# A change to a kernel

A Trainium2 kernel in raw Bass. Each change is traced through the code before it is run; then its result is given, and at the end why.

## The inputs

The reference program's inputs, by name, type and shape:

~~~text
x: float32 [32, 128, 256]
ctx_1024: float32 [32, 128, 256]
mask_BxS2_ik0: int32 [32, 128]
g_xattn: float32 [2]
g_ffn: float32 [2]
L0_xattn_W_Q: float32 [256, 256]
L0_xattn_b_Q: float32 [256]
L0_xattn_W_K: float32 [256, 256]
L0_xattn_b_K: float32 [256]
L0_xattn_W_V: float32 [256, 256]
L0_xattn_b_V: float32 [256]
L0_xattn_W_O: float32 [256, 256]
L0_xattn_b_O: float32 [256]
L0_ffn_router_w: float32 [256, 8]
L0_ffn_router_b: float32 [8]
L0_ffn_W1: float32 [8, 256, 1024]
L0_ffn_b1: float32 [8, 1024]
L0_ffn_W2: float32 [8, 1024, 256]
L0_ffn_b2: float32 [8, 256]
L1_xattn_Wq: float32 [256, 256]
L1_xattn_Wk: float32 [256, 256]
L1_xattn_Wv: float32 [256, 256]
L1_ffn_router_w: float32 [8, 256]
L1_ffn_w_gate: float32 [8, 512, 256]
L1_ffn_w_up: float32 [8, 512, 256]
L1_ffn_w_down: float32 [8, 256, 512]
~~~

## The kernel

This version passes the check below. Parts that the changes do not touch are left out, as marked.

~~~python
from contextlib import ExitStack
import numpy as np
import concourse.bass as bass
from concourse import mybir
F32 = mybir.dt.float32
F32R = mybir.dt.float32r
I32 = mybir.dt.int32
U32 = mybir.dt.uint32
ACT = mybir.ActivationFunctionType
ALU = mybir.AluOpType
AX = mybir.AxisListType
B, S, D, NH, DK = 32, 128, 256, 16, 16
T = B * S
E = 8
F0, F1 = 1024, 512
G = 4
NG = B // G
TS = 256
REG = T + TS
NT = (2 * T - E) // TS + E
ROW = D + 1
W0N = 2 * F0 + 8 * D + 8
W1N = 2 * 2 * F1 + 4 * D
EPS = 1e-5
JIT = 0.02
MAGIC = 0x5F3759DF
NEG_L, NEG_R = 320000.0, 3125.0
NPB, NPT = 3, 3
SHIFT = ((0, 0, 0, 0), (0, 0, 0, 0))
C_ID, C_UT, C_ONE, C_CAUS = 0, 128, 256, 384
C_IOTA = 512
C_REG = C_IOTA + 32
C_LT = C_REG + 32
C_TILE = C_LT + 64
C_TOK = C_TILE + NT - E
C_PAD = C_TOK + 2 * B
NC_ = C_PAD + ROW
def constants():
# ... lines 39 to 44 left out
    c[:, C_IOTA:C_IOTA + 32] = np.tile(np.arange(E), G)
    c[:, C_REG:C_REG + 32] = np.tile(np.arange(E) * REG, G)
# ... lines 47 to 53 left out
class Mark:
    def __init__(self, sem, keys, step=1):
        self.sem, self.step, self.n = sem, step, 0
        self.keys = [k if isinstance(k, tuple) else (k,) for k in keys]
        self.value = {k: (i + 1) * step for i, k in enumerate(self.keys)}
    def __getitem__(self, key):
        return self.sem, self.value[key if isinstance(key, tuple) else (key,)]
    def __call__(self, *key):
        assert self.keys[self.n] == key, (self.sem.name, key, self.keys[self.n])
        self.n += 1
        return self.sem, self.step
class Chain:
    def __init__(self, sem):
        self.sem, self.n = sem, 0
    def up(self):
        self.n += 1
        return self.sem, 1
    @property
    def now(self):
        return self.sem, self.n
class Once:
    def __init__(self, eng):
        self.eng, self.been = eng, {}
    def wait_ge(self, sem, n):
        if n > self.been.get(sem.name, 0):
            self.eng.wait_ge(sem, n)
            self.been[sem.name] = n
class Part:
    def __init__(self, g, lo, hi):
        self.g, self.lo, self.hi, self.n, self.key = g, lo, hi, hi - lo, (g, lo)
        self.js, self.bs = slice(lo, hi), slice(g * G + lo, g * G + hi)
        self.e0 = 16 * g + 4 * hi + 8
        late = g == NG - 1
        self.lt = (self.e0 + 4, self.e0 + 5)
        self.e1 = self.e0 + 6
        (self.max, self.index, self.sel, self.gates, self.exp, self.gates2, self.rk, self.rank, self.rows, self.scatter) = (
            self.e1 + k for k in ((1, 1, 1, 1, 1, 2, 2, 3, 3, 3) if late else (1, 2, 2, 3, 3, 4, 3, 4, 5, 6)))
PARTS = [Part(g, 0, G) for g in range(NG - 1)] + [Part(NG - 1, 0, G - 1), Part(NG - 1, G - 1, G)]
NU = 4 * B
FIRST, LAST = -21, 147
X0, Q0, K0, V0 = (6, 7), (8, 9), (0, 2), (10, 11)
def grp(s, k):
    g, m = divmod(s - k + 16, 16)
    return g if m == 0 and 0 <= g < NG else None
def bat(s, k):
    b, m = divmod(s - k, 4)
    return b if m == 0 and 0 <= b < B else None
def program(nc, A):
    ctx = ExitStack()
    with ctx:
        def sb(name, shape, dt=F32):
            return ctx.enter_context(nc.sbuf_tensor(name, shape, dt))
        def mark(name, keys, step=1):
            return Mark(ctx.enter_context(nc.semaphore(name)), keys, step)
        def chain(name):
            return Chain(ctx.enter_context(nc.semaphore(name)))
        xs_d = [nc.dram_tensor(n, (E * REG, ROW), F32, kind="Internal").ap() for n in ("xs_scr", "xs1_scr")]
        ys_d = [nc.dram_tensor(n, (2 * T, D), F32, kind="Internal").ap() for n in ("ys_scr", "ys1_scr")]
        cst = sb("cst", [128, NC_])
        X = sb("X", [128, B, D])
        KXR = sb("KXR", [128, 2 * 4096], F32R)
        PTR = sb("PTR", [128, 4096], F32R)
        VA = sb("VA", [128, 3, 2, NH, 17])
        WR = sb("WR", [128, 4, 2, 2, D], F32R)
        QR = sb("QR", [128, 2, 2, 2, 512], F32R)
# ... lines 119 to 121 left out
        XR = sb("XR", [128, 2, G, ROW])
        OT = sb("OT", [128, 2, 2, 2, 128], F32R)
        U4 = sb("U4", [128, 4 * ROW + 4 * D + 4])
        MK = sb("MK", [128, 2, G, 128], F32R)
        IR = sb("IR", [128, 128], F32R)
        rw = sb("rw", [128, 2, 2, E])
        rb = sb("rb", [128, E])
        bqk = sb("bqk", [128, 3, 2])
# ... lines 130 to 140 left out
        LG = sb("LG", [128, G, E])
# ... lines 142 to 144 left out
        MM = sb("MM", [128, 2, G, E])
        SEL = sb("SEL", [128, G, E])
        rt = sb("rt", [128, 8, G, E])
        RK = sb("RK", [128, 2, G, E])
        PX = sb("PX", [128, G, E])
        PM = sb("PM", [128, 2, G, E])
        PF = sb("PF", [128, 2, G])
        PI = sb("PI", [128, 2, 2, G], I32)
        GA = sb("GA", [128, 2, 2, B])
        GT = sb("GT", [128, 2, 2, B])
        CR = sb("CR", [128, B + 1, E])
# ... lines 156 to 162 left out
        KX = KXR[:, :].rearrange("p (r z m h k) -> p r z m h k", r=2, z=2, m=2, h=8)
        KXF = KXR[:, :].bitcast(F32).rearrange("p (r n) -> p r n", r=2)
        XS = QR[:, 0, :, 0, :]
        WH = KXR[:, 0:4096]
        WL = KXR[:, 4096:8192]
        HS = [v.rearrange("p (z f n) -> p z f n", z=2, f=8) for v in (PTR[:, 0:4096], WR[:, :, :, :, :].rearrange("p w z t n -> p (w z t n)"))]
        XT = PTR[:, 0:2048].rearrange("p (z t n) -> p z t n", z=2, t=2)
        CT = PTR[:, 2048:4096].rearrange("p (z t n) -> p z t n", z=2, t=2)
        XRf = XR[:, :, :, :].rearrange("p k g d -> p (k g d)")
        b2s = XRf[:, 6 * D:8 * D].rearrange("p (r d) -> p r d", r=2)
        WS = XRf[:, 0:8 * D].rearrange("p (w t n) -> p w t n", w=4, t=2)
        KT = U1[:, 0:4096].bitcast(F32R).rearrange("p (r b z m k) -> p r b z m k", r=2, b=G, z=2, m=2)
        LT = U2[:, 0:1024].rearrange("p (t n) -> p t n", t=2)
        XN = U2[:, 1024:2048].rearrange("p (g d) -> p g d", g=G)
        XR2 = U2[:, 2048:2048 + 2 * G * ROW].rearrange("p (k g d) -> p k g d", k=2, g=G)
        CX = U2[:, 2048:4096].rearrange("p (r t n) -> p r t n", r=2, t=2)
        PB = U3[:, 0:1536].rearrange("p (r h k) -> p r h k", r=3, h=4)
        PT = U3[:, 1536:3072].rearrange("p (r h k) -> p r h k", r=3, h=4)
        MI = U3[:, 3072:3584].bitcast(I32).rearrange("p (g k) -> p g k", g=G)
        MF = U3[:, 3584:4096].rearrange("p (g k) -> p g k", g=G)
        HB = U3[:, 0:4096].rearrange("p (r f n) -> p r f n", r=2, f=8)
        YF = [u[:, i * 2048:(i + 1) * 2048].rearrange("p (k g d) -> p k g d", k=2, g=G) for u in (U1, U2, U3) for i in range(2)]
        YL = U4[:, 0:8 * D].rearrange("p (r k d) -> p r k d", r=4, k=2)
        ON = U4[:, 4 * D:6 * D].rearrange("p (r d) -> p r d", r=2)
        xt = U4[:, 0:4 * ROW].rearrange("p (r a d) -> p r a d", r=2, a=2)
        yo = U4[:, 4 * ROW:4 * ROW + 4 * D].rearrange("p (r a d) -> p r a d", r=2, a=2)
        PS = [ctx.enter_context(nc.psum_tensor(f"ps{i}", [128, 512], F32)) for i in range(8)]
        SB_, PTB, OB, BK, BO_, HBK, YB, XB = PS[0:3], PS[3:5], PS[5], PS[6], PS[7], PS[0:4], PS[4:6], PS[6:8]
        ident = cst[:, C_ID:C_ID + 128]
        oview = A["out"].rearrange("b s d -> s b d")
        xin = A["x"].rearrange("b s d -> s b d")
        def xr(g):
            return XR if g < NG - 1 else XR2
        LL = range(2)
# ... lines 197 to 228 left out
        m_s, m_t, m_av = (mark(n, units) for n in ("m_s", "m_t", "m_av"))
        m_xt, m_q, m_k, m_v = (mark(n, gt2) for n in ("m_xt", "m_q", "m_k", "m_v"))
        m_ot, m_op = mark("m_ot", range(B)), mark("m_op", range(B))
        m_lt, m_lg, m_rk = mark("m_lt", prt2), mark("m_lg", prts), mark("m_rk", prts)
        v_mx, a_p, a_pt = (mark(n, units) for n in ("v_mx", "a_p", "a_pt"))
        a_xt, v_xt, a_q, v_q, a_k, v_k, a_v = (mark(n, gt2) for n in ("a_xt", "v_xt", "a_q", "v_q", "a_k", "v_k", "a_v"))
# ... lines 235 to 242 left out
        v_rs2, a_xr, p_tok, v_lg, v_sel, v_ga1, a_gx, v_ga, v_rk, v_pi = (
            mark(n, prts) for n in ("v_rs2", "a_xr", "p_tok", "v_lg", "v_sel", "v_ga1", "a_gx", "v_ga", "v_rk", "v_pi"))
        v_xr = mark("v_xr", prts)
        a_lt = mark("a_lt", prt2)
# ... lines 247 to 257 left out
        v_c, p_c = chain("v_c"), chain("p_c")
        def w_cols(L, wb, n):
            nf, o2 = NFs[L], (2 * F0, 4 * F1)[L]
            if n < 2:
                fw = (F0, F1)[L] // 2
                return wb[:, 0:o2].rearrange("p (q f) -> p q f", q=o2 // (2 * fw))[:, :, n * fw:(n + 1) * fw]
            half = nf * D // 2
            return wb[:, o2 + (n - 2) * half:o2 + (n - 1) * half]
        def w_raw(L, n):
            if n < 2:
                return U1[:, n * 1024:(n + 1) * 1024].rearrange("p (q f) -> p q f", q=(2, 4)[L])
            return U1[:, n * 1024:n * 1024 + NFs[L] * D // 2]
        def uses_bk(L):
            out = []
            for s in range(FIRST, LAST):
                for name, at, empty in (("xt", X0, v_xt), ("q", Q0, v_q), ("k", K0, v_k), ("v", V0, a_v)):
                    for n in range(2):
                        if (g := grp(s, at[n])) is not None:
                            out.append(((name, g, n), empty[L, g, n]))
                for p in PARTS:
                    for t in range(2):
                        if s == p.lt[t]:
                            out.append((("lt", p.key, t), a_lt[(L,) + p.key + (t,)]))
                    if s == p.e1:
                        out.append((("lg", p.key), v_lg[(L,) + p.key]))
                    if s == p.rk:
                        out.append((("rk", p.key), v_rk[(L,) + p.key]))
            return out
        before = {}
        for L in LL:
            uses = uses_bk(L)
            for (_, empty), (use, _) in zip(uses, uses[1:]):
                before[(L,) + use] = empty
        def bank_free(w, *use):
            if use in before:
                w.wait_ge(*before[use])
        def banks_out(w, L):
            w.wait_ge(*a_p[L, NU - 1])
            w.wait_ge(*a_pt[L, NU - 1])
            w.wait_ge(*v_on[L, B - 1])
            w.wait_ge(*a_v[L, NG - 1, 1])
            w.wait_ge(*v_rk[(L,) + PARTS[-1].key])
            if L == 0:
                w.wait_ge(*v_xup[0, B - 1])
        def experts_out(w, L):
            w.wait_ge(*m_dn[L, NT - 1, 1])
            w.wait_ge(*m_y[L][L, NT - 1, 1])
            w.wait_ge(*v_h[L, NT - 1, 3])
            w.wait_ge(*p_w3[L, NT - 1])
            w.wait_ge(*d_fy[(NT - 1) % 2][L, NT - 1, 1])
            w.wait_ge(*d_fy[NT % 2][L, NT - 2, 1])
        def three(e, o, left, right, first, done):
            (wh, wl), (xh, xl) = left, right
            e.matmul(o, wh, xh, start=first, stop=False)
            e.matmul(o, wh, xl, start=False, stop=False)
            return e.matmul(o, wl, xh, start=False, stop=done)
        def pe_proj(e, L, wi, src, m):
            ms = slice(m * 128, m * 128 + 128)
            for t in range(2):
                ins = three(e, BK[:, :], (WR[:, wi, 0, t, ms], WR[:, wi, 1, t, ms]), (src[:, 0, t], src[:, 1, t]), t == 0, t == 1)
            return ins
        def pe_attention(e, w, L):
            if L == 1:
                experts_out(w, 0)
            for s in range(FIRST, LAST):
# ... lines 323 to 346 left out
                for t in range(2):
                    if (g := grp(s, X0[t])) is not None:
                        w.wait_ge(*v_ln1[L, g])
                        bank_free(w, L, "xt", g, t)
                        for j in range(G):
                            ins = e.transpose(BK[:, j * 128:(j + 1) * 128], XN[:, j, t * 128:(t + 1) * 128], ident)
                        ins.then_inc(*m_xt(L, g, t))
                for m in range(2):
                    if (g := grp(s, Q0[m])) is not None:
                        w.wait_ge(*s_wl[L, 0])
                        w.wait_ge(*v_xt[L, g, 1])
                        bank_free(w, L, "q", g, m)
                        pe_proj(e, L, 0, XT, m).then_inc(*m_q(L, g, m))
                for m in range(2):
                    if (g := grp(s, K0[m])) is not None:
                        w.wait_ge(*s_wl[L, 1])
                        w.wait_ge(*p_ct[L, g])
                        bank_free(w, L, "k", g, m)
                        pe_proj(e, L, 1, CT, m).then_inc(*m_k(L, g, m))
                for h in range(2):
                    if (g := grp(s, V0[h])) is not None:
                        w.wait_ge(*s_wl[L, 2])
                        bank_free(w, L, "v", g, h)
                        for j in range(2):
                            bs = slice((2 * h + j) * 128, (2 * h + j + 1) * 128)
                            for t in range(2):
                                ins = three(e, BK[:, j * 256:(j + 1) * 256], (CT[:, 0, t, bs], CT[:, 1, t, bs]),
                                            (WR[:, 2, 0, t], WR[:, 2, 1, t]), t == 0, t == 1)
                        ins.then_inc(*m_v(L, g, h))
                if L == 0 and s == 1:
# ... lines 377 to 392 left out
                for p in PARTS:
                    k = (L,) + p.key
                    for t in range(2):
                        if s == p.lt[t]:
                            w.wait_ge(*v_xr[k])
                            bank_free(w, L, "lt", p.key, t)
                            for j in range(p.lo, p.hi):
                                ins = e.transpose(BK[:, j * 128:(j + 1) * 128], xr(p.g)[:, 0, j, t * 128:(t + 1) * 128], ident)
                            ins.then_inc(*m_lt(*k, t))
                    if s == p.e1:
                        w.wait_ge(*a_lt[k + (1,)])
                        bank_free(w, L, "lg", p.key)
                        for j in range(p.lo, p.hi):
                            for t in range(2):
                                ins = e.matmul(BK[:, j * E:(j + 1) * E], LT[:, t, j * 128:(j + 1) * 128], rw[:, L, t, :], start=t == 0, stop=t == 1)
                        ins.then_inc(*m_lg(*k))
                    if s == p.rk:
                        w.wait_ge(*v_sel[k])
                        bank_free(w, L, "rk", p.key)
                        sv = SEL[:, p.js].rearrange("p g e -> p (g e)")
                        e.matmul(BK[:, 0:p.n * E], cst[:, C_UT:C_UT + 128], sv, start=True, stop=True)
                        e.matmul(BK[:, 32:32 + p.n * E], cst[:, C_ONE:C_ONE + 128], sv, start=True, stop=True).then_inc(*m_rk(*k))
                if 0 <= s - 2 < NU:
                    i = s - 2
                    b, m, z = i // 4, (i // 2) % 2, i % 2
                    g, j = b // G, b % G
                    v = (2 * g + j // 2) % 3
                    w.wait_ge(*a_pt[L, i])
                    w.wait_ge(*a_v[L, g, j // 2])
                    if i % 4 == 0 and b:
                        w.wait_ge(*v_on[L, b - 1])
# ... lines 424 to 427 left out
        def pe_turn_x(e, w, L, i):
            bank = XB[i % 2]
            w.wait_ge(*d_fx[i % 2][L, i])
            if i >= 2:
                w.wait_ge(*v_x[L, i - 2])
            for t in range(2):
                for a in range(2):
                    ins = e.transpose(bank[:, t * 256 + a * 128:t * 256 + (a + 1) * 128], xt[:, i % 2, a, t * 128:(t + 1) * 128], ident)
            ins.then_inc(*m_x(L, i))
# ... lines 437 to 449 left out
        def pe_down(e, w, L, i):
            nf, o2 = NFs[L], (2 * F0, 4 * F1)[L]
            if i:
                w.wait_ge(*m_y[L][L, i - 1, 1])
            for f in range(nf):
                w.wait_ge(*v_h[L, i, f if L else f // 2])
                w.wait_ge(*l_w[2 + 2 * f // nf][L, i])
                for a in range(2):
                    hs, c = slice(a * 128, a * 128 + 128), o2 + f * D
                    ins = three(e, YB[a][:, 0:D], (HS[i % 2][:, 0, f, hs], HS[i % 2][:, 1, f, hs]), (WH[:, c:c + D], WL[:, c:c + D]), f == 0, f == nf - 1)
                if f % (nf // 2) == nf // 2 - 1:
                    ins.then_inc(*m_dn(L, i, 2 * f // nf))
        def pe_experts(e, w, L):
            banks_out(w, L)
            pe_turn_x(e, w, L, 0)
            for i in range(NT):
                pe_up(e, w, L, i)
                if i + 1 < NT:
                    pe_turn_x(e, w, L, i + 1)
                if i:
                    pe_down(e, w, L, i - 1)
            pe_down(e, w, L, NT - 1)
        def act_attention(e, w, L):
# ... lines 473 to 478 left out
            for i in range((4, 3)[L]):
                if i == 0:
                    w.wait_ge(*s_wq[L])
                e.activation(WR[:, i, 0], WS[:, i], ACT.Copy).then_inc(*s_wh(L, i))
            for s in range(FIRST, LAST):
                if 0 <= s + 2 < NU:
# ... lines 485 to 491 left out
                if 0 <= s < NU:
                    i = s
                    w.wait_ge(*m_t[L, i])
                    if i >= 3:
                        w.wait_ge(*m_av[L, i - 3])
                    e.activation(PT[:, i % 3].rearrange("p h k -> p (h k)"), PTB[i % 2][:, :], ACT.Copy).then_inc(*a_pt(L, i))
                if (g := grp(s, -2)) is not None:
                    w.wait_ge(*d_ctx[g % 2][L, g])
                    if g:
                        w.wait_ge(*m_v[L, g - 1, 1])
                    e.activation(CT[:, 0], CX[:, g % 2], ACT.Copy).then_inc(*a_ct(L, g))
                for t in range(2):
                    if (g := grp(s, X0[t])) is not None:
                        w.wait_ge(*m_xt[L, g, t])
                        if g:
                            w.wait_ge(*m_q[L, g - 1, 1])
                        e.activation(XT[:, 0, t], BK[:, :], ACT.Copy).then_inc(*a_xt(L, g, t))
                for m in range(2):
                    if (g := grp(s, Q0[m])) is not None:
                        w.wait_ge(*m_q[L, g, m])
                        if g >= 2:
                            w.wait_ge(*m_s[L, 16 * (g - 1) - 1])
                        if L == 0:
                            w.wait_ge(*s_bq[0])
                            ins = e.activation(QR[:, g % 2, 0, m], BK[:, :], ACT.Identity, bias=bqk[:, 0, m:m + 1])
                        else:
                            ins = e.activation(QR[:, g % 2, 0, m], BK[:, :], ACT.Copy)
                        ins.then_inc(*a_q(L, g, m))
                for m in range(2):
                    if (g := grp(s, K0[m])) is not None:
                        w.wait_ge(*m_k[L, g, m])
                        bank4 = BK[:, :].rearrange("p (b k) -> p b k", b=G)
                        if g >= 2 and m == 0:
                            for b in range((g - 1) * G - 2, (g - 1) * G):
                                w.wait_ge(*d_k[b % 2][L, b, 7])
# ... lines 527 to 532 left out
                for h in range(2):
                    if (g := grp(s, V0[h])) is not None:
                        n = 2 * g + h
                        w.wait_ge(*m_v[L, g, h])
                        w.wait_ge(*s_va[0])
                        if n >= 3:
                            w.wait_ge(*m_av[L, 8 * (n - 3) + 7])
                        e.activation(VA[:, n % 3, :, :, 0:16], BK[:, :].rearrange("p (b h d) -> p b h d", b=2, h=NH), ACT.Copy).then_inc(*a_v(L, g, h))
                if L == 0 and (b := bat(s, 7)) is not None:
                    w.wait_ge(*m_ot[b])
                    if b >= 2:
                        w.wait_ge(*m_op[b - 2])
                    e.activation(OT[:, b % 2, 0].rearrange("p t n -> p (t n)"), BO_[:, 0:256], ACT.Copy).then_inc(*a_ot(b))
                for p in PARTS:
                    k, g, js = (L,) + p.key, p.g, p.js
                    if s == p.e0 + 4:
                        w.wait_ge(*v_xr[k])
                        if p.lo == 0 and g:
                            w.wait_ge(*d_sc[(g - 1) % 2][L, g - 1, 0, 1, G - 1])
                        e.activation(xr(g)[:, 1, js, 0:D], xr(g)[:, 0, js, 0:D], ACT.Copy).then_inc(*a_xr(*k))
                    for t in range(2):
                        if s == p.lt[t]:
                            cs = slice(p.lo * 128, p.hi * 128)
                            w.wait_ge(*m_lt[k + (t,)])
                            if p.lo == 0 and g:
                                w.wait_ge(*m_lg[L, g - 1, 0])
                            e.activation(LT[:, t, cs], BK[:, cs], ACT.Copy).then_inc(*a_lt(*k, t))
                    if s == p.exp:
                        if L == 0:
                            w.wait_ge(*v_ga1[k])
# ... lines 563 to 567 left out
        def pad(e, w, L, x):
            w.wait_ge(*v_pd[L])
            v = e.value_load(pdi[0:1, x:x + 1], min_val=0, max_val=E * REG - TS)
            e.dma_start(xs_d[L][bass.ds(v, TS), :].rearrange("(a p) d -> p a d", a=2),
                        cst[:, C_PAD:C_PAD + ROW][:, None, :].to_broadcast([128, 2, ROW])).then_inc(*d_pad[x](L))
        def act_w(e, w, L, i, n):
            w.wait_ge(*d_fw[n][L, i])
            if i:
                w.wait_ge(*(m_h[L, i - 1, 2 * n + 1] if n < 2 else m_dn[L, i - 1, n - 2]))
            e.activation(w_cols(L, WH, n), w_raw(L, n), ACT.Copy).then_inc(*a_w[n](L, i))
        def act_turn_x(e, w, L, i):
            w.wait_ge(*m_x[L, i])
            if i:
                w.wait_ge(*m_h[L, i - 1, 3])
            e.activation(XS[:, 0], XB[i % 2][:, :], ACT.Copy).then_inc(*a_x(L, i))
        def act_y(e, w, i):
            w.wait_ge(*m_dn[1, i, 1])
            if i >= 2:
                w.wait_ge(*d_fy[i % 2][1, i - 2, 1])
            for a in range(2):
                e.activation(yo[:, i % 2, a], YB[a][:, 0:D], ACT.Copy).then_inc(*a_y(1, i, a))
        def act_hidden(e, w, L, i, q):
            r = i % 2
# ... lines 591 to 601 left out
        def act_hidden_high(e, w, L, i, q):
            r = i % 2
            w.wait_ge(*(v_hm[i, q] if L else a_h[0, i, q]))
            if i >= 2:
                w.wait_ge(*m_dn[L, i - 2, 1])
            if L == 0:
                ins = e.activation(HS[r][:, 0, 2 * q:2 * q + 2], HB[:, r, 2 * q:2 * q + 2], ACT.Copy)
            else:
                ins = e.activation(HS[r][:, 0, q], HBK[q][:, 256:512], ACT.Copy)
            ins.then_inc(*a_hh(L, i, q))
# ... lines 612 to 643 left out
        def dve_rsqrt_start(e, w, r, js):
            v = rs[:, r, 0, js]
            w.wait_ge(*v_c.now)
            e.tensor_scalar(v, mv[:, r, js, 1], EPS, None, ALU.add).then_inc(*v_c.up())
            w.wait_ge(*v_c.now)
            e.tensor_scalar(rsi[:, r, 0, js], v.bitcast(I32), 1, None, ALU.arith_shift_right).then_inc(*v_c.up())
            w.wait_ge(*v_c.now)
            return e.tensor_scalar(rsi[:, r, 1, js], rsi[:, r, 0, js], -1.0, float(MAGIC), ALU.mult, ALU.add)
# ... lines 652 to 666 left out
        def dve_rests(e, w, L, s):
            for t in range(2):
                if (g := grp(s, X0[t])) is not None:
                    w.wait_ge(*a_xt[L, g, t])
                    e.tensor_tensor(XT[:, 1, t], BK[:, :], XT[:, 0, t].bitcast(F32), ALU.subtract).then_inc(*v_xt(L, g, t))
            for m in range(2):
                if (g := grp(s, Q0[m])) is not None:
                    w.wait_ge(*a_q[L, g, m])
                    hi, lo = QR[:, g % 2, 0, m].bitcast(F32), QR[:, g % 2, 1, m]
                    if L == 0:
                        ins = e.scalar_tensor_tensor(lo, BK[:, :], bqk[:, 0, m:m + 1], hi, ALU.add, ALU.subtract)
                    else:
                        ins = e.tensor_tensor(lo, BK[:, :], hi, ALU.subtract)
                    ins.then_inc(*v_q(L, g, m))
            for m in range(2):
                if (g := grp(s, K0[m])) is not None:
                    w.wait_ge(*a_k[L, g, m])
                    bank4 = BK[:, :].rearrange("p (b k) -> p b k", b=G)
                    hi, lo = KT[:, g % 2, :, 0, m].bitcast(F32), KT[:, g % 2, :, 1, m]
                    if L == 0:
                        ins = e.scalar_tensor_tensor(lo, bank4, bqk[:, 1, m:m + 1], hi, ALU.add, ALU.subtract)
# ... lines 688 to 690 left out
            if L == 0 and (b := bat(s, 7)) is not None:
                w.wait_ge(*a_ot[b])
                oh, ol = (OT[:, b % 2, z].rearrange("p t n -> p (t n)") for z in range(2))
                e.tensor_tensor(ol, BO_[:, 0:256], oh.bitcast(F32), ALU.subtract).then_inc(*v_ot(b))
            if L == 0 and (b := bat(s, 9)) is not None:
                w.wait_ge(*m_op[b])
                w.wait_ge(*p_xb[b])
                e.scalar_tensor_tensor(X[:, b], BO_[:, 0:256], th[:, 0:1], X[:, b], ALU.mult, ALU.add).then_inc(*v_xup(0, b))
            for p in PARTS:
                if s == p.e1:
                    k = (L,) + p.key
                    w.wait_ge(*m_lg[k])
                    lb = BK[:, p.lo * E:p.hi * E].rearrange("p (g e) -> p g e", g=p.n)
                    if L == 0:
                        ins = e.tensor_tensor(LG[:, p.js], lb, rb[:, None, :].to_broadcast([128, p.n, E]), ALU.add)
                    else:
                        ins = e.tensor_copy(LG[:, p.js], lb)
                    ins.then_inc(*v_lg(*k))
                if s == p.rk:
                    k = (L,) + p.key
                    w.wait_ge(*m_rk[k])
                    w.wait_ge(*v_c.now)
                    e.tensor_copy(RK[:, :, 0:p.n], BK[:, 0:64].rearrange("p (z g e) -> p z g e", z=2, g=G)[:, :, 0:p.n]).then_inc(*v_rk(*k))
        def dve_max(e, w, L, p):
            w.wait_ge(*v_lg[(L,) + p.key])
            for j in range(p.lo, p.hi):
                e.max(m8[:, j], LG[:, j]).then_inc(*v_c.up())
        def dve_index(e, w, L, p):
            w.wait_ge(*v_c.now)
            for j in range(p.lo, p.hi):
                e.max_index(i8[:, j], m8[:, j], LG[:, j]).then_inc(*v_c.up())
            w.wait_ge(*v_c.now)
            e.tensor_copy(i8f[:, :, p.js].rearrange("p k g -> p g k"), i8[:, p.js, 0:2]).then_inc(*v_c.up())
        def dve_sel(e, w, L, p):
            js, n = p.js, p.n
            w.wait_ge(*v_c.now)
            io = cst[:, C_IOTA:C_IOTA + n * E].rearrange("p (g e) -> p g e", g=n)
            for z in range(2):
                e.tensor_tensor(MM[:, z, js], io, i8f[:, z, js, None].to_broadcast([128, n, E]), ALU.is_equal).then_inc(*v_c.up())
            w.wait_ge(*v_c.now)
            if p.lo == 0 and p.g:
                w.wait_ge(*m_rk[L, p.g - 1, 0])
            e.tensor_tensor(SEL[:, js], MM[:, 0, js], MM[:, 1, js], ALU.add).then_inc(*v_sel(L, *p.key))
        def dve_gates(e, w, L, p):
            k, js, n = (L,) + p.key, p.js, p.n
            if L == 0:
                e.tensor_tensor(rt[:, 0, js, 0], m8[:, js, 1], m8[:, js, 0], ALU.subtract).then_inc(*v_ga1(*k))
                return
            e.tensor_scalar(rt[:, 0, js], LG[:, js], -1.0, None, ALU.mult).then_inc(*v_c.up())
# ... lines 740 to 742 left out
            for z in range(2):
                vb = m8[:, js, z:z + 1].to_broadcast([128, n, E])
                a, f = rt[:, 1 + 3 * z, js], rt[:, 2 + 3 * z, js]
                e.tensor_tensor(a, LG[:, js], vb, ALU.subtract).then_inc(*v_c.up())
                e.tensor_tensor(f, rt[:, 0, js], vb, ALU.max).then_inc(*v_c.up())
                w.wait_ge(*v_c.now)
# ... lines 749 to 758 left out
        def dve_gates2(e, w, L, p):
            k, js = (L,) + p.key, p.js
            w.wait_ge(*a_gx[k])
            if L == 0:
                e.tensor_scalar(rt[:, 2, js, 0], rt[:, 1, js, 0], 1.0, None, ALU.add).then_inc(*v_c.up())
                w.wait_ge(*v_c.now)
                e.reciprocal(GA[:, 0, 0, p.bs], rt[:, 2, js, 0]).then_inc(*v_c.up())
                w.wait_ge(*v_c.now)
                e.tensor_tensor(GA[:, 0, 1, p.bs], GA[:, 0, 0, p.bs], rt[:, 1, js, 0], ALU.mult).then_inc(*v_c.up())
                return
            for z in range(2):
# ... lines 770 to 773 left out
                w.wait_ge(*v_c.now)
                e.reciprocal(GA[:, 1, z, p.bs], rt[:, 7, js, z]).then_inc(*v_c.up())
        def dve_rank(e, w, L, p):
            k = (L,) + p.key
            w.wait_ge(*v_c.now)
            w.wait_ge(*s_th[0])
            e.tensor_scalar(GT[:, L, :, p.bs], GA[:, L, :, p.bs], th[:, 2 + L:3 + L], None, ALU.mult).then_inc(*v_ga(*k))
            w.wait_ge(*v_rk[k])
            for j in range(p.n):
                b = p.bs.start + j
                w.wait_ge(*v_c.now)
                e.tensor_tensor(CR[:, b + 1], CR[:, b], RK[:, 1, j], ALU.add).then_inc(*v_c.up())
        def dve_rows(e, w, L, p):
            k, js, n = (L,) + p.key, p.js, p.n
            w.wait_ge(*v_c.now)
            e.tensor_tensor(PX[:, js], RK[:, 0, 0:n], CR[:, p.bs], ALU.add).then_inc(*v_c.up())
            w.wait_ge(*v_c.now)
            e.tensor_tensor(PX[:, js], PX[:, js], cst[:, C_REG:C_REG + n * E].rearrange("p (g e) -> p g e", g=n), ALU.add).then_inc(*v_c.up())
            w.wait_ge(*v_c.now)
            for z in range(2):
# ... lines 794 to 800 left out
        def dve_attention(e, w, L):
            if L == 0:
                w.wait_ge(*d_w[7])
                e.tensor_scalar(bqk[:, 0, :], bqk[:, 0, :], -0.25, None, ALU.mult).then_inc(*s_bq(0))
                e.tensor_scalar(IR[:, :], ident, NEG_L, None, ALU.mult).then_inc(*s_ir(0))
            else:
                experts_out(w, 0)
                w.wait_ge(*d_w2[2])
            e.tensor_scalar(WS[:, 0], WS[:, 0], -0.25, None, ALU.mult).then_inc(*s_wq(L))
            for i in range((4, 3)[L]):
                w.wait_ge(*s_wh[L, i])
                if i == 0:
                    w.wait_ge(*s_wq[L])
                e.tensor_tensor(WR[:, i, 1], WS[:, i], WR[:, i, 0].bitcast(F32), ALU.subtract).then_inc(*s_wl(L, i))
            e.memset(CR[:, 0], 0.0).then_inc(*v_c.up())
            for s in range(FIRST, LAST):
# ... lines 817 to 822 left out
                if (b := bat(s, 6)) is not None:
# ... lines 824 to 831 left out
                    e.tensor_tensor(ON[:, b % 2].rearrange("p (h d) -> p h d", h=NH), o[:, :, 0:16],
                                    rec[:, b % 2, :, None].to_broadcast([128, NH, 16]), ALU.mult).then_inc(*v_on(L, b))
                    if L == 1:
                        w.wait_ge(*v_on[1, b])
# ... lines 836 to 876 left out
                if L == 0 and s == 1:
                    e.tensor_copy(ON[:, 0].rearrange("p (t n) -> p t n", t=2), bqk[:, 2, :, None].to_broadcast([128, 2, 128])).then_inc(*s_bo(0))
                if L == 0 and s == 2:
                    w.wait_ge(*s_bomm[0])
                    e.tensor_tensor(bo[:, :], bo[:, :], BO_[:, 0:D], ALU.add).then_inc(*v_c.up())
                    w.wait_ge(*v_c.now)
                    w.wait_ge(*s_th[0])
# ... lines 884 to 962 left out
        def low_w(e, w, L, i, n):
            w.wait_ge(*a_w[n][L, i])
            hi = w_cols(L, WH, n).bitcast(F32)
            e.tensor_tensor(w_cols(L, WL, n), w_raw(L, n), hi, ALU.subtract).then_inc(*l_w[n](L, i))
        def dve_turn_x(e, w, L, i):
            w.wait_ge(*a_x[L, i])
            e.tensor_tensor(XS[:, 1], XB[i % 2][:, :], XS[:, 0].bitcast(F32), ALU.subtract).then_inc(*v_x(L, i))
            if i >= 4:
                w.wait_ge(*d_fy[i % 2][L, i - 4, 1])
            e.tensor_copy(xi[:, i % 4], xt[:, i % 2, :, D]).then_inc(*v_xi(L, i))
        def dve_y(e, w, i):
            w.wait_ge(*m_dn[0, i, 1])
            w.wait_ge(*d_b2[i % 2][i])
            if i >= 2:
                w.wait_ge(*d_fy[i % 2][0, i - 2, 1])
            for a in range(2):
                e.tensor_tensor(yo[:, i % 2, a], YB[a][:, 0:D], b2s[:, i % 2], ALU.add).then_inc(*v_y(0, i, a))
        def dve_hidden(e, w, L, i, q):
            w.wait_ge(*a_hh[L, i, q])
            high, low = HS[i % 2][:, 0].bitcast(F32), HS[i % 2][:, 1]
            if L == 0:
                ins = e.tensor_tensor(low[:, 2 * q:2 * q + 2], HB[:, i % 2, 2 * q:2 * q + 2], high[:, 2 * q:2 * q + 2], ALU.subtract)
            else:
                ins = e.tensor_tensor(low[:, q], HBK[q][:, 256:512], high[:, q], ALU.subtract)
            ins.then_inc(*v_h(L, i, q))
        def dve_gated(e, w, i, q):
            w.wait_ge(*a_h[1, i, q])
            up = HBK[q][:, 256:512]
            e.tensor_tensor(up, HB[:, i % 2, q], up, ALU.mult).then_inc(*v_hm(i, q))
# ... lines 992 to 1055 left out
        def pool_y(e, w, L, i):
            r = i % 2
            w.wait_ge(*v_xi[L, i])
            if i:
                w.wait_ge(*d_fy[1 - r][L, i - 1, 1])
            for a in range(2):
                w.wait_ge(*m_y[L][L, i, a])
                e.indirect_dma_start(ys_d[L], bass.IndirectOffsetOnAxis(ap=xi[:, i % 4, a:a + 1], axis=0), yo[:, r, a, :], None,
                                     bounds_check=2 * T - 1, oob_is_err=False).then_inc(*d_fy[r](L, i, a))
        def pool_experts(e, w, L):
            low_w(e, w, L, 0, 0)
            for i in range(NT):
                if i:
                    low_w(e, w, L, i - 1, 3)
                if i >= 2:
                    pool_y(e, w, L, i - 2)
                if i + 1 < NT:
                    low_w(e, w, L, i + 1, 0)
            low_w(e, w, L, NT - 1, 3)
            for i in (NT - 2, NT - 1):
                pool_y(e, w, L, i)
        def sp_expert(e, w, L, i):
            if i < E:
                return i
            w.wait_ge(*v_tl[L])
            return e.value_load(tvi[0:1, 0, i - E:i - E + 1], min_val=0, max_val=E - 1)
        def sp_fetch(e, w, L, i, n, v):
            if i:
                w.wait_ge(*l_w[n][L, i - 1])
            src = A[("wpack0", "wpack1")[L]][bass.ds(v, 1)].rearrange("e p n -> p (e n)")
            e.dma_start(w_raw(L, n), w_cols(L, src, n)).then_inc(*d_fw[n](L, i))
        def sp_fetch_b1(e, w, i, v):
            if i >= 2:
                w.wait_ge(*a_h[0, i - 2, 3])
            e.dma_start(b1s[:, i % 2], A["wpack0"][bass.ds(v, 1)].rearrange("e p n -> p (e n)")[:, 2 * F0 + 8 * D:W0N]).then_inc(*d_b1[i % 2](i))
# ... lines 1091 to 1104 left out
        def sp_fetch_b2(e, w, i, v):
            if i >= 2:
                w.wait_ge(*v_y[0, i - 2, 1])
            e.dma_start(b2s[:, i % 2], A["L0_ffn_b2"][bass.ds(v, 1)].rearrange("e n -> (e n)").partition_broadcast(128)).then_inc(*d_b2[i % 2](i))
        def sp_load_x(e, g):
            e.dma_start(X[:, g * G:(g + 1) * G, :], xin[:, g * G:(g + 1) * G, :]).then_inc(*d_x[g](g))
# ... lines 1111 to 1193 left out
        def _(e):
            w = Once(e)
            for L in LL:
                sp_attention(e, w, L)
                sp_experts(e, w, L)
            experts_out(w, 1)
            ysv = ys_d[1].rearrange("(k b p) d -> p k b d", k=2, p=128)
            for g in range(NG):
                if g >= 6:
                    w.wait_ge(*v_yf[g - 6])
                for k in range(2):
                    e.dma_start(YF[g % 6][:, k], ysv[:, k, g * G:(g + 1) * G]).then_inc(*d_yf[g % 6](g, k))
        @block.gpsimd
        def _(e):
            w = Once(e)
            for L in LL:
                pool_attention(e, w, L)
                pool_experts(e, w, L)
        @block.scalar
        def _(e):
            w = Once(e)
            for L in LL:
                act_attention(e, w, L)
                act_experts(e, w, L)
            for g in range(NG):
                w.wait_ge(*v_yf[g])
                e.dma_start(oview[:, g * G:(g + 1) * G, :], X[:, g * G:(g + 1) * G, :]).then_inc(*d_out(g))
            w.wait_ge(*d_out[NG - 1])
# ... lines 1222 to 1238 left out
        def _(e):
            w = Once(e)
            for L in LL:
                pe_attention(e, w, L)
                pe_experts(e, w, L)
def kernel(**inputs):
# ... lines 1245 to 1249 left out
    def rows(w):
        e, k, n = w.shape
        return w.reshape(e, k // 128, 128, n).transpose(0, 2, 1, 3).reshape(e, 128, -1)
    def flip(w):
        return w.transpose(0, 2, 1)
# ... lines 1255 to 1270 left out
    for n, a in data.items():
        a = _np.ascontiguousarray(a)
        arrays[f"in_{n}"] = a
        aps[n] = nc.dram_tensor(f"in_{n}", a.shape, _mybir.dt.from_np(a.dtype), kind="ExternalInput").ap()
    aps["out"] = nc.dram_tensor("out_0", (B, S, D), _mybir.dt.float32, kind="ExternalOutput").ap()
# ... lines 1276 to 1279 left out
~~~

## The check

Each version is built for the chip and then run in the instruction-level simulator with its race detector on. The run must end, and the outputs must be finite and agree with the reference within bounds. A version can fail by a data race, a semaphore race, a deadlock, NaN or inf, wrong values, a read of memory that it has not written, or a refusal by the build. The simulator fills memory that was never written with NaN and refuses most reads of bytes that still belong to an earlier tile.

## Change 1, to the kernel above

~~~diff
--- before.py
+++ after.py
@@ -188,6 +188,7 @@
         yo = U4[:, 4 * ROW:4 * ROW + 4 * D].rearrange("p (r a d) -> p r a d", r=2, a=2)
         PS = [ctx.enter_context(nc.psum_tensor(f"ps{i}", [128, 512], F32)) for i in range(8)]
         SB_, PTB, OB, BK, BO_, HBK, YB, XB = PS[0:3], PS[3:5], PS[5], PS[6], PS[7], PS[0:4], PS[4:6], PS[6:8]
+        OL, OR = OB[:, 272:304], OB[:, 304:368]
         ident = cst[:, C_ID:C_ID + 128]
         oview = A["out"].rearrange("b s d -> s b d")
         xin = A["x"].rearrange("b s d -> s b d")
@@ -278,16 +279,14 @@
                     for t in range(2):
                         if s == p.lt[t]:
                             out.append((("lt", p.key, t), a_lt[(L,) + p.key + (t,)]))
-                    if s == p.e1:
-                        out.append((("lg", p.key), v_lg[(L,) + p.key]))
-                    if s == p.rk:
-                        out.append((("rk", p.key), v_rk[(L,) + p.key]))
             return out
-        before = {}
+        before, place = {}, {}
         for L in LL:
-            uses = uses_bk(L)
-            for (_, empty), (use, _) in zip(uses, uses[1:]):
+            uses, nb = uses_bk(L), L + 1
+            for (_, empty), (use, _) in zip(uses, uses[nb:]):
                 before[(L,) + use] = empty
+            for n, (use, _) in enumerate(uses):
+                place[(L,) + use] = (BK, BO_)[n % nb]
         def bank_free(w, *use):
             if use in before:
                 w.wait_ge(*before[use])
@@ -297,6 +296,8 @@
             w.wait_ge(*v_on[L, B - 1])
             w.wait_ge(*a_v[L, NG - 1, 1])
             w.wait_ge(*v_rk[(L,) + PARTS[-1].key])
+            for t in range(2):
+                w.wait_ge(*a_lt[(L,) + PARTS[-1].key + (t,)])
             if L == 0:
                 w.wait_ge(*v_xup[0, B - 1])
         def experts_out(w, L):
@@ -311,10 +312,10 @@
             e.matmul(o, wh, xh, start=first, stop=False)
             e.matmul(o, wh, xl, start=False, stop=False)
             return e.matmul(o, wl, xh, start=False, stop=done)
-        def pe_proj(e, L, wi, src, m):
+        def pe_proj(e, L, bank, wi, src, m):
             ms = slice(m * 128, m * 128 + 128)
             for t in range(2):
-                ins = three(e, BK[:, :], (WR[:, wi, 0, t, ms], WR[:, wi, 1, t, ms]), (src[:, 0, t], src[:, 1, t]), t == 0, t == 1)
+                ins = three(e, bank[:, :], (WR[:, wi, 0, t, ms], WR[:, wi, 1, t, ms]), (src[:, 0, t], src[:, 1, t]), t == 0, t == 1)
             return ins
         def pe_attention(e, w, L):
             if L == 1:
@@ -348,21 +349,22 @@
                     if (g := grp(s, X0[t])) is not None:
                         w.wait_ge(*v_ln1[L, g])
                         bank_free(w, L, "xt", g, t)
+                        bank = place[L, "xt", g, t]
                         for j in range(G):
-                            ins = e.transpose(BK[:, j * 128:(j + 1) * 128], XN[:, j, t * 128:(t + 1) * 128], ident)
+                            ins = e.transpose(bank[:, j * 128:(j + 1) * 128], XN[:, j, t * 128:(t + 1) * 128], ident)
                         ins.then_inc(*m_xt(L, g, t))
                 for m in range(2):
                     if (g := grp(s, Q0[m])) is not None:
                         w.wait_ge(*s_wl[L, 0])
                         w.wait_ge(*v_xt[L, g, 1])
                         bank_free(w, L, "q", g, m)
-                        pe_proj(e, L, 0, XT, m).then_inc(*m_q(L, g, m))
+                        pe_proj(e, L, place[L, "q", g, m], 0, XT, m).then_inc(*m_q(L, g, m))
                 for m in range(2):
                     if (g := grp(s, K0[m])) is not None:
                         w.wait_ge(*s_wl[L, 1])
                         w.wait_ge(*p_ct[L, g])
                         bank_free(w, L, "k", g, m)
-                        pe_proj(e, L, 1, CT, m).then_inc(*m_k(L, g, m))
+                        pe_proj(e, L, place[L, "k", g, m], 1, CT, m).then_inc(*m_k(L, g, m))
                 for h in range(2):
                     if (g := grp(s, V0[h])) is not None:
                         w.wait_ge(*s_wl[L, 2])
@@ -370,7 +372,7 @@
                         for j in range(2):
                             bs = slice((2 * h + j) * 128, (2 * h + j + 1) * 128)
                             for t in range(2):
-                                ins = three(e, BK[:, j * 256:(j + 1) * 256], (CT[:, 0, t, bs], CT[:, 1, t, bs]),
+                                ins = three(e, place[L, "v", g, h][:, j * 256:(j + 1) * 256], (CT[:, 0, t, bs], CT[:, 1, t, bs]),
                                             (WR[:, 2, 0, t], WR[:, 2, 1, t]), t == 0, t == 1)
                         ins.then_inc(*m_v(L, g, h))
                 if L == 0 and s == 1:
@@ -397,21 +399,23 @@
                             w.wait_ge(*v_xr[k])
                             bank_free(w, L, "lt", p.key, t)
                             for j in range(p.lo, p.hi):
-                                ins = e.transpose(BK[:, j * 128:(j + 1) * 128], xr(p.g)[:, 0, j, t * 128:(t + 1) * 128], ident)
+                                ins = e.transpose(place[L, "lt", p.key, t][:, j * 128:(j + 1) * 128], xr(p.g)[:, 0, j, t * 128:(t + 1) * 128], ident)
                             ins.then_inc(*m_lt(*k, t))
                     if s == p.e1:
                         w.wait_ge(*a_lt[k + (1,)])
-                        bank_free(w, L, "lg", p.key)
+                        if p is not PARTS[0]:
+                            w.wait_ge(*v_lg[(L,) + PARTS[PARTS.index(p) - 1].key])
                         for j in range(p.lo, p.hi):
                             for t in range(2):
-                                ins = e.matmul(BK[:, j * E:(j + 1) * E], LT[:, t, j * 128:(j + 1) * 128], rw[:, L, t, :], start=t == 0, stop=t == 1)
+                                ins = e.matmul(OL[:, j * E:(j + 1) * E], LT[:, t, j * 128:(j + 1) * 128], rw[:, L, t, :], start=t == 0, stop=t == 1)
                         ins.then_inc(*m_lg(*k))
                     if s == p.rk:
                         w.wait_ge(*v_sel[k])
-                        bank_free(w, L, "rk", p.key)
+                        if p is not PARTS[0]:
+                            w.wait_ge(*v_rk[(L,) + PARTS[PARTS.index(p) - 1].key])
                         sv = SEL[:, p.js].rearrange("p g e -> p (g e)")
-                        e.matmul(BK[:, 0:p.n * E], cst[:, C_UT:C_UT + 128], sv, start=True, stop=True)
-                        e.matmul(BK[:, 32:32 + p.n * E], cst[:, C_ONE:C_ONE + 128], sv, start=True, stop=True).then_inc(*m_rk(*k))
+                        e.matmul(OR[:, 0:p.n * E], cst[:, C_UT:C_UT + 128], sv, start=True, stop=True)
+                        e.matmul(OR[:, 32:32 + p.n * E], cst[:, C_ONE:C_ONE + 128], sv, start=True, stop=True).then_inc(*m_rk(*k))
                 if 0 <= s - 2 < NU:
                     i = s - 2
                     b, m, z = i // 4, (i // 2) % 2, i % 2
@@ -505,7 +509,7 @@
                         w.wait_ge(*m_xt[L, g, t])
                         if g:
                             w.wait_ge(*m_q[L, g - 1, 1])
-                        e.activation(XT[:, 0, t], BK[:, :], ACT.Copy).then_inc(*a_xt(L, g, t))
+                        e.activation(XT[:, 0, t], place[L, "xt", g, t][:, :], ACT.Copy).then_inc(*a_xt(L, g, t))
                 for m in range(2):
                     if (g := grp(s, Q0[m])) is not None:
                         w.wait_ge(*m_q[L, g, m])
@@ -513,14 +517,14 @@
                             w.wait_ge(*m_s[L, 16 * (g - 1) - 1])
                         if L == 0:
                             w.wait_ge(*s_bq[0])
-                            ins = e.activation(QR[:, g % 2, 0, m], BK[:, :], ACT.Identity, bias=bqk[:, 0, m:m + 1])
+                            ins = e.activation(QR[:, g % 2, 0, m], place[L, "q", g, m][:, :], ACT.Identity, bias=bqk[:, 0, m:m + 1])
                         else:
-                            ins = e.activation(QR[:, g % 2, 0, m], BK[:, :], ACT.Copy)
+                            ins = e.activation(QR[:, g % 2, 0, m], place[L, "q", g, m][:, :], ACT.Copy)
                         ins.then_inc(*a_q(L, g, m))
                 for m in range(2):
                     if (g := grp(s, K0[m])) is not None:
                         w.wait_ge(*m_k[L, g, m])
-                        bank4 = BK[:, :].rearrange("p (b k) -> p b k", b=G)
+                        bank4 = place[L, "k", g, m][:, :].rearrange("p (b k) -> p b k", b=G)
                         if g >= 2 and m == 0:
                             for b in range((g - 1) * G - 2, (g - 1) * G):
                                 w.wait_ge(*d_k[b % 2][L, b, 7])
@@ -537,7 +541,7 @@
                         w.wait_ge(*s_va[0])
                         if n >= 3:
                             w.wait_ge(*m_av[L, 8 * (n - 3) + 7])
-                        e.activation(VA[:, n % 3, :, :, 0:16], BK[:, :].rearrange("p (b h d) -> p b h d", b=2, h=NH), ACT.Copy).then_inc(*a_v(L, g, h))
+                        e.activation(VA[:, n % 3, :, :, 0:16], place[L, "v", g, h][:, :].rearrange("p (b h d) -> p b h d", b=2, h=NH), ACT.Copy).then_inc(*a_v(L, g, h))
                 if L == 0 and (b := bat(s, 7)) is not None:
                     w.wait_ge(*m_ot[b])
                     if b >= 2:
@@ -556,7 +560,7 @@
                             w.wait_ge(*m_lt[k + (t,)])
                             if p.lo == 0 and g:
                                 w.wait_ge(*m_lg[L, g - 1, 0])
-                            e.activation(LT[:, t, cs], BK[:, cs], ACT.Copy).then_inc(*a_lt(*k, t))
+                            e.activation(LT[:, t, cs], place[L, "lt", p.key, t][:, cs], ACT.Copy).then_inc(*a_lt(*k, t))
                     if s == p.exp:
                         if L == 0:
                             w.wait_ge(*v_ga1[k])
@@ -668,20 +672,20 @@
             for t in range(2):
                 if (g := grp(s, X0[t])) is not None:
                     w.wait_ge(*a_xt[L, g, t])
-                    e.tensor_tensor(XT[:, 1, t], BK[:, :], XT[:, 0, t].bitcast(F32), ALU.subtract).then_inc(*v_xt(L, g, t))
+                    e.tensor_tensor(XT[:, 1, t], place[L, "xt", g, t][:, :], XT[:, 0, t].bitcast(F32), ALU.subtract).then_inc(*v_xt(L, g, t))
             for m in range(2):
                 if (g := grp(s, Q0[m])) is not None:
                     w.wait_ge(*a_q[L, g, m])
-                    hi, lo = QR[:, g % 2, 0, m].bitcast(F32), QR[:, g % 2, 1, m]
+                    hi, lo, bank = QR[:, g % 2, 0, m].bitcast(F32), QR[:, g % 2, 1, m], place[L, "q", g, m]
                     if L == 0:
-                        ins = e.scalar_tensor_tensor(lo, BK[:, :], bqk[:, 0, m:m + 1], hi, ALU.add, ALU.subtract)
+                        ins = e.scalar_tensor_tensor(lo, bank[:, :], bqk[:, 0, m:m + 1], hi, ALU.add, ALU.subtract)
                     else:
-                        ins = e.tensor_tensor(lo, BK[:, :], hi, ALU.subtract)
+                        ins = e.tensor_tensor(lo, bank[:, :], hi, ALU.subtract)
                     ins.then_inc(*v_q(L, g, m))
             for m in range(2):
                 if (g := grp(s, K0[m])) is not None:
                     w.wait_ge(*a_k[L, g, m])
-                    bank4 = BK[:, :].rearrange("p (b k) -> p b k", b=G)
+                    bank4 = place[L, "k", g, m][:, :].rearrange("p (b k) -> p b k", b=G)
                     hi, lo = KT[:, g % 2, :, 0, m].bitcast(F32), KT[:, g % 2, :, 1, m]
                     if L == 0:
                         ins = e.scalar_tensor_tensor(lo, bank4, bqk[:, 1, m:m + 1], hi, ALU.add, ALU.subtract)
@@ -700,7 +704,7 @@
                 if s == p.e1:
                     k = (L,) + p.key
                     w.wait_ge(*m_lg[k])
-                    lb = BK[:, p.lo * E:p.hi * E].rearrange("p (g e) -> p g e", g=p.n)
+                    lb = OL[:, p.lo * E:p.hi * E].rearrange("p (g e) -> p g e", g=p.n)
                     if L == 0:
                         ins = e.tensor_tensor(LG[:, p.js], lb, rb[:, None, :].to_broadcast([128, p.n, E]), ALU.add)
                     else:
@@ -710,7 +714,7 @@
                     k = (L,) + p.key
                     w.wait_ge(*m_rk[k])
                     w.wait_ge(*v_c.now)
-                    e.tensor_copy(RK[:, :, 0:p.n], BK[:, 0:64].rearrange("p (z g e) -> p z g e", z=2, g=G)[:, :, 0:p.n]).then_inc(*v_rk(*k))
+                    e.tensor_copy(RK[:, :, 0:p.n], OR.rearrange("p (z g e) -> p z g e", z=2, g=G)[:, :, 0:p.n]).then_inc(*v_rk(*k))
         def dve_max(e, w, L, p):
             w.wait_ge(*v_lg[(L,) + p.key])
             for j in range(p.lo, p.hi):
~~~

### Trace

1. The diff, hunk by hunk:
 - New names `OL = OB[:, 272:304]` and `OR = OB[:, 304:368]`, both in `PS[5]`.
 - `uses_bk` loses "lg" and "rk". `before` now pairs each use with the one `nb = L + 1` later, and `place` names bank `BK` or `BO_`.
 - `banks_out` gains two `a_lt` waits.
 - `pe_proj` takes a bank; PE writers of xt, q, k, v and lt use `place`.
 - The PE logits matmul goes to `OL` behind the previous `v_lg`; the rank matmuls go to `OR` behind the previous `v_rk`.
 - ACT readers of xt, q, k, v and lt use `place`.
 - DVE readers of xt, q and k use `place`; the logits read uses `OL`, and the `RK` copy uses `OR`.

2. Columns. The attention output is read as `o[:, :, 0:16]` with `VA` of shape [.., NH, 17], so it fills 16*17 = 272 columns. `OL` needs 4*8 = 32 columns, 272 to 303. `OR` needs 64, 304 to 367. The bank holds 512 fp32. No byte overlaps, and each matmul output stays in one bank.

3. Does `place` have a key for every lookup? `place[(L,) + use]` with use `("lt", p.key, t)` gives `(L, "lt", p.key, t)`, the same tuple as `place[L, "lt", p.key, t]`. The xt, q, k and v keys are `(L, name, g, n)`. All exist. `PARTS.index(p)` finds the object itself.

4. Rotation in layer 0: nb = 1, so every use is in `BK` and `zip(uses, uses[1:])` pairs neighbours as before. In layer 1, nb = 2: use 0 is in BK, use 1 in BO_, use 2 in BK and waits for use 0's empty. A middle use n waits for n-2, which is the last user of its bank. The empties are the last reader of each use: `v_xt`, `v_q`, `v_k`, `a_v`, `a_lt`. The PE walk has the order xt, q, k, v, then parts, the order of `uses_bk`. That holds.

5. Is BO_ free in layer 1? The printed OT and output projection readers are under `L == 0`. The experts' `XB` is PS[6:8]. The layer-1 attention on PE starts with `experts_out(w, 0)`, which waits `v_h[0, 38, 3]` (NT = 8184//256 + 8 = 39). `v_h` is reached only after `m_h`, after the last turned x. The first two layer-1 uses have no entry in `before` and rest on that wait. PE lines 323 to 346, 377 to 392 and 424 to 427 are left out; nothing printed uses BO_ there in layer 1.

6. Leaving attention: `banks_out` waits `v_rk` of the last part (the final OR reader), `a_pt`, `v_on`, `a_v` and now both last `a_lt`. The last lt uses sit at s = 140 and 141, one in each layer-1 bank, and both are covered. The lt before them on the same banks were waited for by `before`. Good.

7. LT and SEL reuse: LT is overwritten after `m_lg[L, g-1, 0]`, SEL after `m_rk[L, p.g-1, 0]`; both are unchanged. `OL` reuse has the previous `v_lg`, `OR` reuse the previous `v_rk`. The bytes of the two strips are protected against themselves.

8. Flags: a logits matmul with `start=t == 0` clears the bits over the whole bank. The two matmuls of each logits column group are adjacent on PE, so nothing cuts them. The attention matmul's own flags are in the omitted lines. Each output contracts over 128 keys, so nothing printed requires several matmuls to accumulate there. No fault is provable here.

9. Now bank 5 as one RAM. Does anything keep PE's write to `OL` apart from DVE's read of the attention output in `OB`? Take g = 0: hi = 4, e0 = 24, lt = (28, 29), e1 = 30. DVE's batch step is `bat(s, 6)`: at s = 30, b = 6. Its output read feeds `v_on(L, 6)` and needs attention unit 27 (i = 4*6+3), which PE issues at s = 29 since i = s-2.
 PE at s = 30 reaches the part block first. Its waits are `w.wait_ge(*a_lt[k + (1,)])` and, for PARTS[0], nothing more. Only after that does the AV block run `if i % 4 == 0 and b: w.wait_ge(*v_on[L, b - 1])` with i = 28, b = 7, waiting for `v_on[6]`. So the wait that guards the bank comes after the logits matmul.

10. Does `a_lt[0, 0, 0, 1]` imply `v_on[0, 6]`? ACT raises it at s = 29 after `m_lt`, which PE raised at s = 29 before AV unit 27. The division for batch 6 depends on that later unit. So no ordering through ACT exists. Earlier PE waits at s = 30: xt, q, k and v are issued at s = 16g-16+k, that is for g = 3 at 32 + k; X0 gives 38 and 39, K0 gives 32 and 34, and none is at 30. Group 2 has Q0 at 24 and 25, V0 at 26 and 27. None waits for `v_on[6]` in print. The omitted lines 323 to 346 hold the score and transpose part; scores for later units need only SB_ and Q/K buffers, though what they wait for cannot be read.

11. The reverse direction: DVE reads `OL` in `dve_rests` after `m_lg`. PE right after the logits matmul starts AV unit 28 into OB, waiting for `a_pt`, `a_v` and `v_on[6]`, but not `v_lg`. At s = p.rk = 33, PE writes `OR` and then AV unit 31 into the same bank, with i % 4 = 3, so not even the `v_on` wait applies. DVE copies `OR` after `m_rk` and signals `v_rk`; PE never waits for this `v_rk` before unit 31. This case needs no omitted PE line before it: the matmul and the AV block are adjacent in print. `a_pt[31]` comes from ACT at s = 31 and cannot imply a DVE read of rank sums made at s = 33; `a_v` is older still.

12. Significance: the Trainium skill's PSUM page says that a TensorE write and a VectorE read in one bank and quadrant at once raise PSUM_COLLISION, disjoint columns included, and that guarding must be by bank. All operands span 128 partitions, so every quadrant is shared. Before the change, logits and ranks lived in BK, where `bank_free` kept PE off the bank until `v_lg` or `v_rk`. The diff removed that exclusion. The pattern repeats for groups 0 to 6; the late parts (e1 = 138, 142) are after the last AV step, s = 129.

13. Deadlock: the new waits point to earlier parts (for (7,3), rk at 144 waits the `v_rk` of step 140). No cycle.

14. Weighing: byte ordering, rotation and keys hold. The fault is the bank shared by PE and DVE without order at s = 30 and s = 33, met already in layer 0. It is expected to be reported as a PSUM bank conflict. The remaining doubt is whether the detector judges disjoint columns of a bank as a conflict.

Verdict before the run: it fails with a data race (chance of passing: 21 in 100).

### Result

The version failed with a data race.

~~~text
PsumBankConflict: PSUM bank conflict (core 0): DVE READ(ps5) and the earlier PE WRITE(ps5) both use PSUM bank 5, partitions 0-31, and nothing orders them: the earlier instruction is PE instruction #573 and engine DVE is only synchronized with PE instructions through #560.
Prior Instruction I-21078 :  PE Matmult out=[dt.float32@ps5_set+288:[[512, 128], [1, 8]]] in=[dt.float32@rw_set+8:[[32, 128], [1, 8]], dt.float32@U2_set+768:[[4104, 128], [1, 128]]] start_tensor_calc=False stop_tensor_calc=True tile_size=(128, 128) tile_position=(0, 0) 
Current Instruction I-15091 : DVE Reciprocal wait:S[m_av]>=28 out=[dt.float32@rec_set:[[32, 128], [1, 16]]] in=[dt.float32@ps5_set+16:[[512, 128], [17, 16]]]  update:S[v_c]++1
~~~

## Trying a fix

Step 9 found this. PE #573 writes `ps5+288`, the third column group of `OL`, while the DVE Reciprocal, released by `m_av` 28, reads `OB`. PE needs `v_on` before `OL`, plus `v_lg` and `v_rk` before its next bank write, including the late rank-to-logits case.

~~~diff
--- before.py
+++ after.py
@@ -404,4 +404,5 @@
                     if s == p.e1:
                         w.wait_ge(*a_lt[k + (1,)])
+                        w.wait_ge(*v_on[L, min((s - 2) // 4, B) - 1])
                         if p is not PARTS[0]:
                             w.wait_ge(*v_lg[(L,) + PARTS[PARTS.index(p) - 1].key])
@@ -410,4 +411,5 @@
                                 ins = e.matmul(OL[:, j * E:(j + 1) * E], LT[:, t, j * 128:(j + 1) * 128], rw[:, L, t, :], start=t == 0, stop=t == 1)
                         ins.then_inc(*m_lg(*k))
+                        w.wait_ge(*v_lg[k])
                     if s == p.rk:
                         w.wait_ge(*v_sel[k])
@@ -417,4 +419,5 @@
                         e.matmul(OR[:, 0:p.n * E], cst[:, C_UT:C_UT + 128], sv, start=True, stop=True)
                         e.matmul(OR[:, 32:32 + p.n * E], cst[:, C_ONE:C_ONE + 128], sv, start=True, stop=True).then_inc(*m_rk(*k))
+                        w.wait_ge(*v_rk[k])
                 if 0 <= s - 2 < NU:
                     i = s - 2
~~~

The index gives `v_on[L, 6]` at s = 30 and `v_on[L, 31]` at 138 and 142. Waiting for `v_lg` and `v_rk` closes the reverse direction. The new risk is deadlock if DVE needs a later PE instruction before those reads; printed reads need only AV units from earlier steps. At s = 33, DVE also needs `m_op[6]`, likely issued before the parts. Omitted AV flags and layer-1 uses of `BO_` remain doubts. Chance of passing: 84 in 100.

The patched version deadlocked.

~~~text
DeadlockException: Deadlock detected!
simulate(): machine quiescent with 53 timeline(s) still parked — deadlock:
  core 0 I-15153: parked on SemWait { wait: SyncWait { sync_type: semaphore, id: 159, ant_name: Some("m_av"), wait_mode: sem_ge_imm, wait_value: Some(32), wait_reg: None }, receive_overhead_ns: 7 }
  core 0 I-15155: parked on DeviceAcquire { device: Engine { engine: DVE, component: WAIT_STAGE }, role: OTHER, parts: DeviceParts { mask: 65535, mode: 0 } }
  core 0 I-173: parked on SemWait { wait: SyncWait { sync_type: semaphore, id: 157, ant_name: Some("m_s"), wait_mode: sem_ge_imm, wait_value: Some(40), wait_reg: None }, receive_overhead_ns: 0 }
  core 0 I-21144: parked on DeviceAcquire { device: Engine { engine: PE, component: WAIT_STAGE }, role: OTHER, parts: DeviceParts { mask: 65535, mode: 0 } }
[cut]
~~~

### A second try, on top of the first

The first patch fell short: its `v_rk` wait ahead of AV unit 31 created this deadlock. DVE is parked on `m_av` 32, the division of batch 7, which needs AV unit 31. PE issues that unit at s = 33 after the rank matmuls, so it likely waits for `v_rk` there; the message is cut before a PE semaphore wait. The `RK` copy therefore likely follows that division; the call of `dve_rests` is not printed. The `v_lg` wait differs: the original K0 use at s = 32 already waited for `v_lg` before AV units 30 and 31. No wait can both isolate ranks written between units 30 and 31 and let this division go first. The repair must give ranks a bank free of AV, guarded by `v_rk`: the rotation through `BK` and `BO_`. Logits stay in `OL`.

~~~diff
--- before.py
+++ after.py
@@ -189,5 +189,5 @@
         PS = [ctx.enter_context(nc.psum_tensor(f"ps{i}", [128, 512], F32)) for i in range(8)]
         SB_, PTB, OB, BK, BO_, HBK, YB, XB = PS[0:3], PS[3:5], PS[5], PS[6], PS[7], PS[0:4], PS[4:6], PS[6:8]
-        OL, OR = OB[:, 272:304], OB[:, 304:368]
+        OL = OB[:, 272:304]
         ident = cst[:, C_ID:C_ID + 128]
         oview = A["out"].rearrange("b s d -> s b d")
@@ -280,4 +280,6 @@
                         if s == p.lt[t]:
                             out.append((("lt", p.key, t), a_lt[(L,) + p.key + (t,)]))
+                    if s == p.rk:
+                        out.append((("rk", p.key), v_rk[(L,) + p.key]))
             return out
         before, place = {}, {}
@@ -414,10 +416,9 @@
                     if s == p.rk:
                         w.wait_ge(*v_sel[k])
-                        if p is not PARTS[0]:
-                            w.wait_ge(*v_rk[(L,) + PARTS[PARTS.index(p) - 1].key])
+                        bank_free(w, L, "rk", p.key)
+                        bank = place[L, "rk", p.key]
                         sv = SEL[:, p.js].rearrange("p g e -> p (g e)")
-                        e.matmul(OR[:, 0:p.n * E], cst[:, C_UT:C_UT + 128], sv, start=True, stop=True)
-                        e.matmul(OR[:, 32:32 + p.n * E], cst[:, C_ONE:C_ONE + 128], sv, start=True, stop=True).then_inc(*m_rk(*k))
-                        w.wait_ge(*v_rk[k])
+                        e.matmul(bank[:, 0:p.n * E], cst[:, C_UT:C_UT + 128], sv, start=True, stop=True)
+                        e.matmul(bank[:, 32:32 + p.n * E], cst[:, C_ONE:C_ONE + 128], sv, start=True, stop=True).then_inc(*m_rk(*k))
                 if 0 <= s - 2 < NU:
                     i = s - 2
@@ -718,5 +719,5 @@
                     w.wait_ge(*m_rk[k])
                     w.wait_ge(*v_c.now)
-                    e.tensor_copy(RK[:, :, 0:p.n], OR.rearrange("p (z g e) -> p z g e", z=2, g=G)[:, :, 0:p.n]).then_inc(*v_rk(*k))
+                    e.tensor_copy(RK[:, :, 0:p.n], place[L, "rk", p.key][:, 0:64].rearrange("p (z g e) -> p z g e", z=2, g=G)[:, :, 0:p.n]).then_inc(*v_rk(*k))
         def dve_max(e, w, L, p):
             w.wait_ge(*v_lg[(L,) + p.key])
~~~

In layer 0 the rank use returns to its original bank and its next user waits for `v_rk`, after AV unit 31. In layer 1 it alternates like every other use, and the walk order still matches PE. `banks_out` covers the last two uses. Logits keep `v_on` before and `v_lg` after them. The tighter `v_lg` wait and omitted layer-1 users of `BO_` are the remaining risks; neither has a printed counterexample. Chance of passing: 85 in 100.

The patched version passed the check.

The pass bears out the bank cure and the `v_rk` deadlock as a whole; no hunk ran alone or on a chip. The patch cures, but gives up the ranks' move and makes PE stop for `v_lg`. The copy's place after the division, and `m_op[6]` before the parts, were guesses at left-out lines. "No wait can both isolate ranks" is false: in that guessed order, waiting for `v_rk` before PE's next write to the bank would do, that is before unit 32 and its like, and in the late case before the last part's logits (untried).

## Why change 1 failed

The deciding rule is the Trainium skill's PSUM page: guard by bank × quadrant, since a TensorE write against a VectorE read collides even at disjoint columns. Before the change `bank_free` guarded logits and ranks in BK. A chip whose two accesses overlap would raise PSUM_COLLISION and could return wrong data (not run). The deadlock's rule: an in-order engine may not wait for a signal that needs one of its own later instructions.

The trace in hindsight. The forecast before the first run was right. Step 9 decided it: it named the exact pair, logits write at s = 30 against DVE's read of batch 6. Step 10 rested partly on left-out PE lines; the message settles it: it gives the PE write as the earlier of the two and says that nothing orders them, so no left-out PE line made that write wait for `v_on[6]`. The doubt in step 14 on disjoint columns is settled: the checker objects. Step 11's reverse pairs were not reported by a run. In the patched version `v_lg` closes the logits pair, and the rank pair is gone because the ranks left that bank. The first try put a `v_rk` wait before unit 31, and that version deadlocked. If the guessed order is right, step 11 is false on unit 31: the `RK` copy comes after a division that needs unit 31, so those two cannot overlap, and the open rank pair is the copy against unit 32, which waits for `v_on[7]` but not for `v_rk`. Step 12 sets the late parts aside as past the last AV step and misses one pair there: the logits at s = 142 have no printed wait for the `v_rk` of the ranks written at s = 140.

To carry over. When a small PSUM result is moved into spare columns of a bank that another engine reads, check that every PE write there is ordered after that bank's last reader in the same quadrants, whatever columns it reads, and that the existing guard comes before the new write. Before adding a wait, check that its signal does not need an instruction that the waiting engine issues later.
